# Two cross-attention layers with quantised gated feed-forward and masked self-attention

A Trainium2 kernel in raw Bass, and a series of changes to it. Each change is traced through the code, then its result is given.

The kernel works through eight sequences of 256 tokens in four units of two. Phase A normalises tokens and context, runs cross-attention with four heads, a quantised gated feed-forward, and cross-attention with eight heads, and stores `qkv` and `xb` to DRAM scratch. Phase B reloads them and runs sixteen-head attention and the output projection. PSUM is a ring of four slots: the PE adds to `psum_filled` with each job it fills, and the engine that empties a slot adds to that slot's `slot_taken`. Each engine runs its own stream, and named semaphores order SBUF buffers between engines and, through `link`, between vector instructions.

## The inputs

The reference program's inputs, by name, type and shape:

~~~text
x: float32 [8, 256, 256]
ctx_768: float32 [8, 256, 192]
mask_BxS2_bk0: bool [8, 256]
L0_xattn_ln_x_g: float32 [192]
L0_xattn_ln_x_b: float32 [192]
L0_xattn_ln_l_g: float32 [256]
L0_xattn_ln_l_b: float32 [256]
L0_xattn_qn_g: float32 [64]
L0_xattn_kn_g: float32 [64]
L0_xattn_Wq: float32 [256, 256]
L0_xattn_Wkv: float32 [512, 192]
L0_xattn_Wlkv: float32 [512, 256]
L0_xattn_Wo: float32 [256, 256]
L0_xattn_bo: float32 [256]
L0_ffn_w_gate: float32 [1024, 256]
L0_ffn_w_up: float32 [1024, 256]
L0_ffn_w_down: float32 [256, 1024]
L1_xattn_Wq: float32 [256, 512]
L1_xattn_Wk: float32 [192, 512]
L1_xattn_Wv: float32 [192, 512]
L1_xattn_Wo: float32 [512, 256]
L1_xattn_bo: float32 [256]
L1_ffn_g_info: float32 [12, 2, 256]
L1_ffn_W_qkv: float32 [256, 768]
L1_ffn_W_proj: float32 [256, 256]
L1_ffn_b_proj: float32 [256]
~~~

## The kernel

This version passes the check below. Parts that the changes do not touch are left out, as marked.

~~~python
from contextlib import ExitStack
import concourse.bass as bass
import numpy as np
from concourse import mybir
from concourse.alu_op_type import AluOpType as ALU
F32 = mybir.dt.float32
BF16 = mybir.dt.bfloat16
U8 = mybir.dt.uint8
ACT = mybir.ActivationFunctionType
X = mybir.AxisListType.X
P = 128
BATCH, SEQ, C, CTX = 8, 256, 256, 192
UB = 2
UNITS = BATCH // UB
QT = SEQ // P
TILES = UB * QT
CC = C // P
CTX1 = CTX - P
H1, H3, H4 = 4, 8, 16
D = 64
D4 = 16
G = 4
INNER = 1024
REG = 5
MASKED = 3.0e38
ROUND = 1.5 * 2.0 ** 23
SLOTS = 4
LN_EPS, RMS_EPS, Q_EPS = 1e-5, 1e-8, 1e-5
GX0, GX1, BX0, BX1, GL0, GL1, BL0, BL1, QG, KG = range(10)
BO1, BO3, BPROJ, GINFO = range(4)
def skewed(groups, key_tiles, max_jobs, extra):
    jobs = [("max", 0, n) for n in range(max_jobs)]
    for i in range(groups):
        if i + 1 < groups:
            jobs += [("max", i + 1, n) for n in range(max_jobs)]
        jobs += [(extra, i, 0)]
        jobs += [("scores", i, kt) for kt in range(key_tiles)]
        if i:
            jobs += [("pv", i - 1, 0)]
    return jobs + [("pv", groups - 1, 0)]
ATT1 = [("a1",) + j for j in skewed(UB, 4, 4, "shift")]
ATT3 = [("a3",) + j for j in skewed(UB * 2, 2, 2, "shift")]
JOBS_A = (
# ... lines 44 to 57 left out
    def maxima(i):
        head = [("qT4", i // per), ("kT4", i // per)] if i % per == 0 else []
        return head + [("max4", i, n) for n in range(QT)]
# ... lines 61 to 68 left out
JOBS_B = order_b()
GROUPS_B = UB * (H4 // G)
A1_GROUPS, A3_GROUPS = UB, UB * 2
SHIFTS_A = A1_GROUPS + A3_GROUPS
EXPS_A = A1_GROUPS * 4 + A3_GROUPS * 2
DVE_A, DVE_B = 50, 25
FENCES_A, FENCES_B = 4, UB
class Ring:
    def __init__(self, jobs, filled_before=0, freed_before=(0,) * SLOTS):
        self.at = {j: n for n, j in enumerate(jobs)}
        self.n = len(jobs)
        self.filled_before, self.freed_before = filled_before, freed_before
        self.per_slot = [len(range(s, self.n, SLOTS)) for s in range(SLOTS)]
    def slot(self, job):
        return self.at[job] % SLOTS
    def filled(self, u, job):
        return u * self.n + (self.filled_before + self.at[job] + 1)
    def free(self, u, job):
        s = self.slot(job)
        return u * self.per_slot[s] + (self.freed_before[s] + self.at[job] // SLOTS)
    def taken(self, u, job):
        return self.free(u, job) + 1
    def after(self, units):
        return (self.filled_before + units * self.n,
                tuple(f + units * p for f, p in zip(self.freed_before, self.per_slot)))
def build(nc, x, ctx_in, mask_row, mask_col, cols, rows, w1q, w1kv, w1lkv, w1o, wg, wu, wd,
# ... lines 95 to 97 left out
    qkv_dram = nc.dram_tensor("qkv_scratch", (UNITS, P, TILES, 3 * C), F32, kind="Internal").ap()
    xb_dram = nc.dram_tensor("xb_scratch", (UNITS, P, TILES, C), F32, kind="Internal").ap()
# ... lines 100 to 103 left out
    with es:
        def sb(name, shape, dt=F32, stack=None):
            return (stack or es).enter_context(nc.sbuf_tensor("sb_" + name, shape, dt))
        def sem(name):
            return es.enter_context(nc.semaphore(name))
        psum = es.enter_context(nc.psum_tensor("psum", [P, SLOTS, 1024], F32))
# ... lines 110 to 121 left out
        def sa(name, shape, dt=F32):
            return sb(name, shape, dt, ea)
# ... lines 124 to 159 left out
        KT = sa("KT", [P, 4 * UB * SEQ])
        KTb = sa("KTb", [P, 4 * UB * SEQ], BF16)
        V = sa("V", [P, 32, D + 1])
# ... lines 163 to 197 left out
        def sbb(name, shape, dt=F32):
            return sb(name, shape, dt, eb)
# ... lines 200 to 207 left out
        VV = sbb("VV", [P, TILES, H4, 2, D4 + 1])
# ... lines 209 to 220 left out
        eb.close()
        consts_in, w1_in, wf_in, w3_in = sem("consts_in"), sem("w1_in"), sem("wf_in"), sem("w3_in")
        x_in, ctx_loaded, row_in = sem("x_in"), sem("ctx_loaded"), sem("row_in")
        xb_stored, qkv_stored = sem("xb_stored"), sem("qkv_stored")
        qkvB_in, xB_in, out_stored = sem("qkvB_in"), sem("xB_in"), sem("out_stored")
        psum_filled = sem("psum_filled")
        slot_taken = [sem(f"slot_taken{s}") for s in range(SLOTS)]
        dve_step = sem("dve_step")
        pool_fence = sem("pool_fence")
        half_ready, consts_ready, zeros_ready = sem("half_ready"), sem("consts_ready"), sem("zeros_ready")
        weights_ready, wabs_ready, wmean_psum = sem("weights_ready"), sem("wabs_ready"), sem("wmean_psum")
        wmean_read, cols_ready = sem("wmean_read"), sem("cols_ready")
        gsum_ready, gpow_ready = sem("gsum_ready"), sem("gpow_ready")
        var_ready, rstd_ready = sem("var_ready"), sem("rstd_ready")
        xin_read, norm_ready, nctx_ready = sem("xin_read"), sem("norm_ready"), sem("nctx_ready")
        mask_ready, xb_ready = sem("mask_ready"), sem("xb_ready")
        sq_ready, ss_ready, rms_ready = sem("sq_ready"), sem("ss_ready"), sem("rms_ready")
        qk_ready, cast_ready = sem("qk_ready"), sem("cast_ready")
        shift_ready = sem("shift_ready")
        fq_ready, gate_scale, tanh_done = sem("fq_ready"), sem("gate_scale"), sem("tanh_done")
        hrnd_ready, hq_ready = sem("hrnd_ready"), sem("hq_ready")
        qkv_ready, prod_ready = sem("qkv_ready"), sem("prod_ready")
        ssim_ready, cos_ready, sims_ready = sem("ssim_ready"), sem("cos_ready"), sem("sims_ready")
        ext_ready, ext_all, masks_ready = sem("ext_ready"), sem("ext_all"), sem("masks_ready")
        zerosB_ready, qcol_ready = sem("zerosB_ready"), sem("qcol_ready")
        aug_ready, vv_ready = sem("aug_ready"), sem("vv_ready")
        kT4b_ready = sem("kT4b_ready")
        o4_ready = sem("o4_ready")
        block = es.enter_context(nc.Block())
        def kt1(c, b):
            return slice((c * UB + b) * 2 * SEQ, (c * UB + b + 1) * 2 * SEQ)
        def kt3(c, b):
            return slice(c * UB * SEQ + b * SEQ, c * UB * SEQ + (b + 1) * SEQ)
        def toks(b, t=None):
            return slice(b * SEQ, (b + 1) * SEQ) if t is None else slice((b * QT + t) * P, (b * QT + t + 1) * P)
        def bcast(ap, shape):
            return ap.to_broadcast(shape)
        def wait_taken(eng, ring, u, job):
            eng.wait_ge(slot_taken[ring.slot(job)], ring.taken(u, job))
        @block.sync
        def _(sp):
            sp.dma_start(ident[:, :], ident_in).then_inc(consts_in, 16)
            sp.dma_start(cols_sb[:, :], cols).then_inc(consts_in, 16)
            sp.dma_start(mask8[:, :], mask_col).then_inc(consts_in, 16)
            sp.dma_start(rows_sb[:, :, :], rows).then_inc(consts_in, 16)
            sp.dma_start(selb[:, :, :], sel_in).then_inc(consts_in, 16)
            sp.dma_start(ctx[:, :, :], ctx_t[0]).then_inc(ctx_loaded, 16)
            sp.dma_start(xin[:, :, :], x_t[0]).then_inc(x_in, 16)
            sp.dma_start(row8[:, :], mask_row[0]).then_inc(row_in, 16)
            sp.dma_start(w1c[:, 0, :], w1kv[0:P, :]).then_inc(w1_in, 16)
            sp.dma_start(w1c[0:CTX1, 1, :], w1kv[P:CTX, :]).then_inc(w1_in, 16)
            sp.dma_start(w1l[:, :, 0:C], w1q.rearrange("(c p) n -> p c n", p=P)).then_inc(w1_in, 16)
            sp.dma_start(w1l[:, :, C:3 * C], w1lkv.rearrange("(c p) n -> p c n", p=P)).then_inc(w1_in, 16)
            sp.dma_start(wo1[:, :, :], w1o.rearrange("(c p) n -> p c n", p=P)).then_inc(w1_in, 16)
            for s, w in zip(wstage, (wg, wu, wd)):
                sp.dma_start(s, w.rearrange("(c p) n -> p c n", p=P)).then_inc(wf_in, 16)
            sp.dma_start(wq3[:, :, :], w3q.rearrange("(c p) n -> p c n", p=P)).then_inc(w3_in, 16)
            for w, src in ((wk3, w3k), (wv3, w3v)):
                sp.dma_start(w[:, 0, :], src[0:P, :]).then_inc(w3_in, 16)
                sp.dma_start(w[0:CTX1, 1, :], src[P:CTX, :]).then_inc(w3_in, 16)
            sp.dma_start(wo3[:, :, :], w3o.rearrange("(c p) n -> p c n", p=P)).then_inc(w3_in, 16)
            sp.dma_start(w4[:, :, :], w4qkv.rearrange("(c p) n -> p c n", p=P)).then_inc(w3_in, 16)
            sp.dma_start(wp4[:, :, :], w4p.rearrange("(c p) n -> p c n", p=P)).then_inc(w3_in, 16)
            def store_a(u):
                sp.wait_ge(qkv_ready, u + 1)
                sp.dma_start(qkv_dram[u], qkv).then_inc(qkv_stored, 16)
                sp.wait_ge(xb_ready, u * 3 + 3)
                sp.dma_start(xb_dram[u], xb[:, :, :]).then_inc(xb_stored, 16)
            with sp.Fori(1, UNITS) as nxt:
                sp.wait_ge(nctx_ready, nxt)
                sp.wait_ge(psum_filled, nxt * ra.n + (ra.filled(0, ("ctxT",)) - ra.n))
                sp.dma_start(ctx[:, :, :], ctx_t[nxt]).then_inc(ctx_loaded, 16)
                sp.wait_ge(mask_ready, nxt)
                sp.wait_ge(xin_read, nxt)
                sp.wait_ge(xb_ready, nxt * 3 - 2)
                sp.dma_start(xin[:, :, :], x_t[nxt]).then_inc(x_in, 16)
                sp.dma_start(row8[:, :], mask_row[nxt]).then_inc(row_in, 16)
                store_a(nxt - 1)
            store_a(UNITS - 1)
            sp.wait_ge(qkv_stored, 16 * UNITS)
            sp.wait_ge(xb_stored, 16 * UNITS)
            sp.wait_ge(masks_ready, 1)
            sp.dma_start(qkvB[:, :, :], qkv_dram[0]).then_inc(qkvB_in, 16)
            sp.dma_start(xB[:, :, :], xb_dram[0]).then_inc(xB_in, 16)
            with sp.Fori(1, UNITS) as nxt:
                sp.wait_ge(aug_ready, nxt)
                sp.wait_ge(vv_ready, nxt)
                sp.dma_start(qkvB[:, :, :], qkv_dram[nxt]).then_inc(qkvB_in, 16)
                wait_taken(sp, rb, nxt - 1, ("proj",))
                sp.dma_start(out_t[nxt - 1], xo[:, :, :]).then_inc(out_stored, 16)
                sp.dma_start(xB[:, :, :], xb_dram[nxt]).then_inc(xB_in, 16)
            wait_taken(sp, rb, UNITS - 1, ("proj",))
            sp.dma_start(out_t[UNITS - 1], xo[:, :, :]).then_inc(out_stored, 16)
            sp.wait_ge(out_stored, 16 * UNITS)
        @block.gpsimd
        def _(pool):
            fences = [0, 0]
            def fence(u, in_b=0):
                pool.wait_ge(pool_fence, u * (FENCES_B if in_b else FENCES_A)
                             + (in_b * UNITS * FENCES_A + fences[in_b]))
                pool.tensor_tensor(scratch[:, 0:1], half[:, 0:1], half[:, 0:1], ALU.mult)\
                    .then_inc(pool_fence, 1)
                fences[in_b] += 1
# ... lines 324 to 332 left out
            with pool.Fori(0, UNITS) as u:
                def inverse_sd(event, row):
                    pool.wait_ge(var_ready, u * 6 + event + 1)
                    pool.tensor_tensor(rstd[:, row, :], mv[:, row, :, 1], half[:, 0:TILES],
                                       ALU.pow).then_inc(rstd_ready, 1)
                def add_row(src, row):
                    pool.tensor_tensor(xb[:, :, :], src[:, :, :],
                                       bcast(rows_sb[:, row:row + 1, :], [P, TILES, C]), ALU.add)\
                        .then_inc(xb_ready, 1)
                inverse_sd(0, 0)
                inverse_sd(1, 1)
# ... lines 344 to 350 left out
                    pool.tensor_tensor(sq[:, t, :, :], qk[:, t, :, :], qk[:, t, :, :], ALU.mult)\
                        .then_inc(sq_ready, 1)
                pool.wait_ge(ss_ready, u + 1)
                pool.tensor_tensor(ss[:, :, :], ss[:, :, :],
                                   half[:, 0:48].rearrange("p (t h) -> p t h", t=TILES), ALU.pow)\
                    .then_inc(rms_ready, 1)
                wait_taken(pool, ra, u, ("qT1",))
                fence(u)
                pool.tensor_copy(QTb[:, 0:2, :, :], QTt[:, 0:2, :, :])
                wait_taken(pool, ra, u, ("kcT1",))
                fence(u)
                pool.tensor_copy(KTb[:, :], KT[:, :]).then_inc(cast_ready, 1)
                inverse_sd(3, 0)
                wait_taken(pool, ra, u, ("k3", 1))
                fence(u)
                pool.tensor_copy(KTb[:, :], KT[:, :])
                wait_taken(pool, ra, u, ("down",))
                inverse_sd(4, 0)
                add_row(xcur, BO3)
                wait_taken(pool, ra, u, ("q3", 1))
                fence(u)
                pool.tensor_copy(QTb[:, :, :, :], QTt[:, :, :, :]).then_inc(cast_ready, 1)
                inverse_sd(5, 0)
                wait_taken(pool, ra, u, ("wo3",))
                add_row(xcur, BPROJ)
                pool.wait_ge(qkv_ready, u + 1)
                pool.tensor_tensor(prod, qkv[:, :, 0:C], qkv[:, :, 0:C], ALU.mult)
                pool.tensor_tensor(prod2, qkv[:, :, 0:C],
                                   bcast(rows_sb[:, GINFO:GINFO + 1, :], [P, TILES, C]),
                                   ALU.mult).then_inc(prod_ready, 1)
                pool.wait_ge(ssim_ready, u + 1)
                pool.tensor_tensor(ssim[:, 0, :, :], ssim[:, 0, :, :],
                                   half[:, :].rearrange("p (t h) -> p t h", t=TILES), ALU.pow)\
                    .then_inc(cos_ready, 1)
            assert fences[0] == FENCES_A
            pool.wait_ge(ext_ready, 1)
            pool.partition_all_reduce(mall[:, :], mm2[:, :], P, bass.bass_isa.ReduceOp.max)\
                .then_inc(ext_all, 1)
            pool.wait_ge(masks_ready, 1)
# ... lines 390 to 393 left out
            with pool.Fori(0, UNITS) as u:
                for b in range(UB):
                    wait_taken(pool, rb, u, ("kT4", b))
                    fence(u, 1)
                    pool.tensor_copy(KT4b[:, b, :, :, :], KT4[:, b, :, :, :]).then_inc(kT4b_ready, 1)
        @block.scalar
        def _(act):
# ... lines 401 to 408 left out
            with act.Fori(0, UNITS) as u:
                def take(job):
                    act.wait_ge(psum_filled, ra.filled(u, job))
                    return psum[:, ra.slot(job), :], slot_taken[ra.slot(job)]
                def col(n, r=slice(0, P)):
                    return cols_sb[r, n:n + 1]
# ... lines 415 to 442 left out
                for name, half_of in (("klT1", 1), ("kcT1", 0)):
                    slot, taken = take((name,))
                    keys = KT[:, :].rearrange("p (cb s n) -> p cb s n", s=2, n=SEQ)[:, :, half_of, :]
                    act.activation(keys, slot.rearrange("p (cb n) -> p cb n", n=SEQ), ACT.Copy,
                                   scale=col(KG)).then_inc(taken, 1)
                def exps(tag, i, kt):
                    slot, taken = take((tag, "scores", i, kt))
                    bias = {"bias": mbias[:, i * QT + kt:i * QT + kt + 1]} if tag == "a1" and kt < QT else {}
                    act.activation(probs[:, i % 2, kt, :], slot, ACT.Exp, **bias).then_inc(taken, 1)
                def copy_out(job, dst, n=1024):
                    slot, taken = take(job)
                    act.activation(dst, slot[:, 0:n], ACT.Copy).then_inc(taken, 1)
                def flat(ap):
                    return ap.rearrange("p a n -> p (a n)")
                act.wait_ge(mask_ready, u + 1)
                for tag, kind, i, n in ATT1:
                    if kind == "scores":
# ... lines 460 to 464 left out
                def tanh(t):
                    slot, _ = take(("gate", t))
                    act.activation(th[t % 2], slot, ACT.Tanh, scale=dgate[:, t:t + 1]).then_inc(tanh_done, 1)
                def quantised(t):
                    act.wait_ge(hrnd_ready, u * TILES + t + 1)
                    if t:
                        act.wait_ge(psum_filled, ra.filled(u, ("hT", t - 1)))
                    act.activation(hq[:, :], hrnd, ACT.Copy, bias=-ROUND).then_inc(hq_ready, 1)
                    slot, taken = take(("hT", t))
                    act.activation(hT[:, t, :, :].rearrange("p c n -> p (c n)"),
                                   slot.bitcast(BF16)[:, 0:1024], ACT.Copy).then_inc(taken, 1)
# ... lines 476 to 505 left out
            with act.Fori(0, UNITS) as u:
                def take(job):
                    act.wait_ge(psum_filled, rb.filled(u, job))
                    return psum[:, rb.slot(job), :], slot_taken[rb.slot(job)]
                act.wait_ge(qkvB_in, u * 16 + 16)
# ... lines 511 to 539 left out
        def _(pe):
# ... lines 541 to 546 left out
            with pe.Fori(0, UNITS) as u:
                def begin(job):
                    pe.wait_ge(slot_taken[ra.slot(job)], ra.free(u, job))
                    return psum[:, ra.slot(job), :]
                def transposes(slot, src, chunks, width=P):
                    for c in chunks:
                        for t in range(TILES):
                            last = pe.transpose(slot[0:width, c % 2 * 512 + t * P:c % 2 * 512 + t * P + P],
                                                src(t, c), ident[:, :])
                    return last
                def product(dst, lhs, rhs, n):
                    for c in range(n):
                        last = pe.matmul(dst, lhs(c), rhs(c), start=c == 0, stop=c == n - 1)
                    return last
# ... lines 561 to 586 left out
                pe.wait_ge(qk_ready, u + 1)
                for name, h0 in (("qT1", 0), ("klT1", 4), ("kcT1", 8)):
                    slot = begin((name,))
                    transposes(slot, lambda t, c: qk[:, t, h0 + 2 * c:h0 + 2 * c + 2, :].rearrange("p h d -> p (h d)"),
                               [0, 1]).then_inc(psum_filled, 1)
                def shift_T(i, first):
                    slot = begin(job)
                    pe.wait_ge(shift_ready, u * SHIFTS_A + first + i + 1)
                    for t in range(QT):
                        last = pe.transpose(slot.bitcast(BF16)[0:2 * G, t * P:t * P + P],
                                            mshift[:, i % 2, t, :], identb[:, :])
                    last.then_inc(psum_filled, 1)
                def scores(slot, i, c0, b, keys):
                    for c in range(2):
                        bank = slice(512 * c, 512 * c + 512)
                        for hp in range(2):
                            half_bank = slice(512 * c + SEQ * hp, 512 * c + SEQ * hp + SEQ)
                            pe.matmul(slot[:, half_bank], selb[:, 2 * c + hp, :], mT[:, :],
                                      start=hp == 0, stop=False, skip_group_check=True)
                        last = pe.matmul(slot[:, bank], keys(c0 + c), QTt[:, c0 + c, :, toks(b)],
                                         start=False, stop=True, skip_group_check=True)
                    last.then_inc(psum_filled, 1)
                def probs_v(slot, i, key_tiles, v):
                    for t in range(QT):
                        for h in range(G):
                            last = product(slot[:, 512 * t + h * (D + 1):512 * t + (h + 1) * (D + 1)],
                                           lambda kt: probs[:, i % 2, kt, h * SEQ + t * P:h * SEQ + t * P + P],
                                           lambda kt: v(kt, h), key_tiles)
                    last.then_inc(psum_filled, 1)
                pe.wait_ge(cast_ready, u * 2 + 1)
                pe.wait_ge(mask_ready, u + 1)
                for job in ATT1:
                    _, kind, i, n = job
# ... lines 620 to 627 left out
                        last.then_inc(psum_filled, 1)
                    elif kind == "shift":
                        shift_T(i, 0)
                    elif kind == "scores":
                        slot = begin(job)
                        wait_taken(pe, ra, u, ("a1", "shift", i, 0))
                        scores(slot, i, 0, i, lambda c: KT[:, kt1(c, i)][:, n * P:n * P + P])
                    else:
                        slot = begin(job)
                        wait_taken(pe, ra, u, ("a1", "scores", i, 3))
                        probs_v(slot, i, 4, lambda kt, h: V[:, (i * 4 + kt) * H1 + h, :])
                slot = begin(("oT1",))
                wait_taken(pe, ra, u, ("a1", "pv", A1_GROUPS - 1, 0))
                transposes(slot, lambda t, c: o[:, t, c * P:c * P + P], [0, 1]).then_inc(psum_filled, 1)
                slot = begin(("wo1",))
                wait_taken(pe, ra, u, ("oT1",))
                for t in range(TILES):
                    last = product(slot[:, t * C:t * C + C], lambda c: oT[:, c, t * P:t * P + P],
                                   lambda c: wo1[:, c, :], 2)
                last.then_inc(psum_filled, 1)
                slot = begin(("fT",))
                pe.wait_ge(fq_ready, u + 1)
# ... lines 650 to 654 left out
                pe.wait_ge(weights_ready, 1)
                wait_taken(pe, ra, u, ("fT",))
                def gate_up(t):
                    for name, w in (("gate", wgb), ("up", wub)):
                        slot = begin((name, t))
                        for n in range(2):
                            last = product(slot[:, 512 * n:512 * n + 512], lambda c: fT[:, c, t * P:t * P + P],
                                           lambda c: w[:, c, 512 * n:512 * n + 512], 2)
                        last.then_inc(psum_filled, 1)
                gate_up(0)
                for t in range(TILES):
                    if t + 1 < TILES:
                        gate_up(t + 1)
                    slot = begin(("hT", t))
                    pe.wait_ge(hq_ready, u * TILES + t + 1)
                    for c in range(8):
                        last = pe.transpose(slot.bitcast(BF16)[:, c * P:c * P + P], hq[:, c * P:c * P + P],
                                            identb[:, :])
                    last.then_inc(psum_filled, 1)
                slot = begin(("down",))
                for t in range(TILES):
                    wait_taken(pe, ra, u, ("hT", t))
# ... lines 677 to 680 left out
                for n in range(2):
                    slot = begin(("k3", n))
                    for c in range(2):
                        cols3 = slice((2 * n + c) * P, (2 * n + c + 1) * P)
# ... lines 685 to 702 left out
                for n in range(2):
                    slot = begin(("q3", n))
                    for k in range(2):
                        cols3 = slice((2 * n + k) * P, (2 * n + k + 1) * P)
# ... lines 707 to 710 left out
                for job in ATT3:
# ... lines 712 to 720 left out
                        last.then_inc(psum_filled, 1)
                    elif kind == "shift":
                        shift_T(i, A1_GROUPS)
                    elif kind == "scores":
                        slot = begin(job)
                        wait_taken(pe, ra, u, ("a3", "shift", i, 0))
                        scores(slot, i, 2 * g, b, lambda c: KT[:, kt3(c, b)][:, n * P:n * P + P])
                    else:
                        slot = begin(job)
                        wait_taken(pe, ra, u, ("a3", "scores", i, QT - 1))
                        probs_v(slot, i, QT, lambda kt, h: V[:, (b * QT + kt) * H3 + g * G + h, :])
                for n in range(2):
                    slot = begin(("oT3", n))
                    wait_taken(pe, ra, u, ("a3", "pv", A3_GROUPS - 1, 0))
                    transposes(slot, lambda t, c: o[:, t, c * P:c * P + P], [2 * n, 2 * n + 1])\
                        .then_inc(psum_filled, 1)
                slot = begin(("wo3",))
                wait_taken(pe, ra, u, ("oT3", 1))
                for t in range(TILES):
                    last = product(slot[:, t * C:t * C + C], lambda c: oT[:, c, t * P:t * P + P],
                                   lambda c: wo3[:, c, :], 4)
                last.then_inc(psum_filled, 1)
                slot = begin(("xT4",))
                pe.wait_ge(norm_ready, u * 3 + 3)
                transposes(slot, lambda t, c: norm[:, t, c * P:c * P + P], [0, 1]).then_inc(psum_filled, 1)
                wait_taken(pe, ra, u, ("xT4",))
                for t in range(TILES):
# ... lines 748 to 752 left out
            with pe.Fori(0, UNITS) as u:
                def begin(job):
                    pe.wait_ge(slot_taken[rb.slot(job)], rb.free(u, job))
                    return psum[:, rb.slot(job), :]
                pe.wait_ge(aug_ready, u + 1)
                pe.wait_ge(qcol_ready, u + 1)
                pe.wait_ge(vv_ready, u + 1)
                for job in JOBS_B:
# ... lines 761 to 763 left out
                    if kind in ("qT4", "kT4"):
                        src = q_aug if kind == "qT4" else k_aug
                        for c in range(4):
                            for t in range(QT):
                                last = pe.transpose(slot[:, c * SEQ + t * P:c * SEQ + t * P + P],
                                                    src[:, i * QT + t, c * G:c * G + G, :]
                                                    .rearrange("p h d -> p (h d)"), ident[:, :])
                    elif kind == "max4":
                        if job[2] == 0:
                            wait_taken(pe, rb, u, ("qT4", b))
                            pe.wait_ge(kT4b_ready, u * UB + b + 1)
                        for n in range(2):
                            last = pe.matmul(slot[:, 512 * n:512 * n + 512],
                                             qTb4[:, b, c, job[2] * P:job[2] * P + P],
                                             KT4b[:, b, c, 2 * n:2 * n + 2, :], start=True, stop=True)
                    elif kind == "qm":
                        wait_taken(pe, rb, u, ("max4", i, QT - 1))
                        for t in range(QT):
                            last = pe.transpose(slot[:, t * P:t * P + P],
                                                q_aug[:, b * QT + t, c * G:c * G + G, :]
                                                .rearrange("p h d -> p (h d)"), ident[:, :])
                    elif kind == "scores4":
                        wait_taken(pe, rb, u, ("qm", i))
                        kt = job[2]
                        for h in range(G):
                            last = pe.matmul(slot[:, h * SEQ:h * SEQ + SEQ], KT4[:, b, c, h, kt * P:kt * P + P],
                                             QTm[:, i % 2, :], start=True, stop=True)
                    elif kind == "pv4":
                        wait_taken(pe, rb, u, ("scores4", i, QT - 1))
                        w = 2 * (D4 + 1)
                        for t in range(QT):
                            for h in range(G):
                                for kt in range(QT):
                                    last = pe.matmul(
                                        slot[:, 512 * t + h * w:512 * t + (h + 1) * w],
                                        probsB[:, i % 2, kt, h * SEQ + t * P:h * SEQ + t * P + P],
                                        VV[:, b * QT + kt, c * G + h, :, :].rearrange("p s d -> p (s d)"),
                                        start=kt == 0, stop=kt == QT - 1)
                    elif kind == "oT4":
                        pe.wait_ge(o4_ready, u * GROUPS_B + GROUPS_B)
                        for c in range(2):
                            for t in range(TILES):
                                last = pe.transpose(slot[:, 512 * c + t * P:512 * c + t * P + P],
                                                    o4[:, t, c * P:c * P + P], ident[:, :])
                    else:
                        wait_taken(pe, rb, u, ("oT4",))
                        for t in range(TILES):
                            for c in range(2):
# ... lines 812 to 815 left out
        def _(dve):
            steps = [0, 0]
            def link0(ins):
                steps[0] += 1
                ins.then_inc(dve_step, 1)
                dve.wait_ge(dve_step, steps[0])
# ... lines 822 to 849 left out
            with dve.Fori(0, UNITS) as u:
                def link(ins):
                    steps[1] += 1
                    ins.then_inc(dve_step, 1)
                    dve.wait_ge(dve_step, u * DVE_A + (base + steps[1]))
                def take(job):
                    dve.wait_ge(psum_filled, ra.filled(u, job))
                    return psum[:, ra.slot(job), :], slot_taken[ra.slot(job)]
                def moments(src, row):
                    for t in range(TILES):
                        ins = dve.bn_stats(stats[:, row, t, :], src[:, t, :])
                    link(ins)
                    dve.memset(scratch[:, 1:2], 0.0)
                    for t in range(TILES):
                        ins = dve.bn_aggr(mv[:, row, t, :], stats[:, row, t, :])
                    link(ins)
                    dve.tensor_scalar(mv[:, row, :, 1], mv[:, row, :, 1], LN_EPS, None, ALU.add)\
                        .then_inc(var_ready, 1)
                def normalise(dst, src, event, row):
                    dve.wait_ge(rstd_ready, u * 6 + event + 1)
                    for t in range(TILES):
                        ins = dve.tensor_scalar(dst[:, t, :], src[:, t, :], mv[:, row, t, 0:1],
                                                rstd[:, row, t:t + 1], ALU.subtract, ALU.mult)
                    return ins
# ... lines 874 to 876 left out
                moments(xin, 1)
                dve.wait_ge(row_in, u * 16 + 16)
                dve.tensor_scalar(mbias[:, :], mask8[:, bass.ds(u * TILES, TILES)], -1.0, MASKED, ALU.add, ALU.mult)
                dve.tensor_scalar(mrow[:, :, 0:SEQ], row8[:, :].rearrange("p (b n) -> p b n", b=UB), -1.0, MASKED, ALU.add, ALU.mult)\
                    .then_inc(mask_ready, 1)
                normalise(nctx, ctx, 0, 0).then_inc(nctx_ready, 1)
                dve.wait_ge(psum_filled, u * ra.n)
# ... lines 884 to 939 left out
                attention(ATT1, lambda i: (i, 0))
                dve.wait_ge(xb_ready, u * 3 + 1)
                slot, taken = take(("wo1",))
                dve.tensor_tensor(xcur[:, :, :].rearrange("p t c -> p (t c)"),
# ... lines 944 to 947 left out
                def scale_of(row, ts):
                    link(dve.tensor_scalar(amax[:, row, ts], amax[:, row, ts], Q_EPS, None, ALU.max))
                    link(dve.reciprocal(qscale[:, row, ts], amax[:, row, ts]))
                    link(dve.tensor_scalar(qscale[:, row, ts], qscale[:, row, ts], 127.0, None, ALU.mult))
# ... lines 952 to 964 left out
                for t in range(TILES):
# ... lines 966 to 969 left out
                    wait_taken(dve, ra, u, ("gate", t))
                    slot, taken = take(("up", t))
                    dve.scalar_tensor_tensor(hid, hid, gain[:, one], slot, ALU.mult, ALU.mult).then_inc(taken, 1)
                    wait_taken(dve, ra, u, ("up", t))
                    link(dve.tensor_reduce(amax[:, 1, one], hid, X, ALU.max, apply_absolute_value=True))
                    scale_of(1, one)
                    dve.wait_ge(hq_ready, u * TILES + t)
                    dve.tensor_scalar(hrnd, hid, qscale[:, 1, one], ROUND, ALU.mult, ALU.add)\
                        .then_inc(hrnd_ready, 1)
                    dve.wait_ge(hrnd_ready, u * TILES + t + 1)
                link(dve.tensor_scalar(ddown[:, :], amax[:, 1, :], wmean[:, 2:3], 1.0 / 127.0, ALU.mult, ALU.mult))
                slot, taken = take(("down",))
                for t in range(TILES):
                    ins = dve.scalar_tensor_tensor(xcur[:, t, :], slot[:, t * C:t * C + C], ddown[:, t:t + 1],
                                                   xcur[:, t, :], ALU.mult, ALU.add)
                ins.then_inc(taken, 1)
                wait_taken(dve, ra, u, ("down",))
                moments(xcur, 0)
                normalise(norm, xcur, 4, 0).then_inc(norm_ready, 1)
                attention(ATT3, lambda i: (i // 2, i % 2 * G))
                dve.wait_ge(xb_ready, u * 3 + 2)
                slot, taken = take(("wo3",))
                dve.tensor_tensor(xcur[:, :, :].rearrange("p t c -> p (t c)"),
                                  xb[:, :, :].rearrange("p t c -> p (t c)"), slot, ALU.add).then_inc(taken, 1)
                wait_taken(dve, ra, u, ("wo3",))
                moments(xcur, 0)
                normalise(norm, xcur, 5, 0).then_inc(norm_ready, 1)
# ... lines 997 to 1001 left out
                link(dve.tensor_tensor(ssim[:, 0, :, :], ssim[:, 0, :, :], ssim[:, 1, :, :], ALU.mult))
                dve.tensor_reduce(sims[:, bass.ds(u * TILES, TILES)], ssim[:, 0, :, :], X, ALU.add)\
                    .then_inc(sims_ready, 1)
            assert steps[1] == DVE_A, steps
# ... lines 1006 to 1011 left out
            def link1(ins):
                count[0] += 1
                ins.then_inc(dve_step, 1)
                dve.wait_ge(dve_step, base + count[0])
# ... lines 1016 to 1033 left out
            with dve.Fori(0, UNITS) as u:
                def link(ins):
                    steps[1] += 1
                    ins.then_inc(dve_step, 1)
                    dve.wait_ge(dve_step, u * DVE_B + (base + steps[1]))
                def take(job):
                    dve.wait_ge(psum_filled, rb.filled(u, job))
                    return psum[:, rb.slot(job), :], slot_taken[rb.slot(job)]
                dve.wait_ge(psum_filled, u * rb.n + rb.filled_before)
                dve.memset(q_aug[:, :, :, D4:D4 + 1], 0.0).then_inc(qcol_ready, 1)
                link(dve.tensor_copy(msel[:, :, :], masks[:, :, bass.ds(u * TILES, TILES)]))
                dve.wait_ge(qkvB_in, u * 16 + 16)
                for t in range(TILES):
# ... lines 1047 to 1053 left out
                for job in JOBS_B:
                    if job[0] == "max4":
                        _, i, t = job
                        b, c = i // (H4 // G), i % (H4 // G)
# ... lines 1058 to 1061 left out
                    elif job[0] == "pv4":
# ... lines 1063 to 1076 left out
                        dve.tensor_tensor(tmp4[:, i % 2, :, :, :], outs[:, :, :, 0:D4],
                                          bcast(coef[:, i % 2, :, :].rearrange("p t (h o) -> p t h o", o=1),
                                                [P, QT, 2 * G, D4]), ALU.mult).then_inc(taken, 1)
                        wait_taken(dve, rb, u, job)
                        dve.tensor_tensor(
                            o4[:, b * QT:b * QT + QT, c * G * D4:(c + 1) * G * D4].rearrange("p t (h d) -> p t h d", d=D4),
# ... lines 1083 to 1089 left out
def kernel(**a):
    import concourse.bacc as bacc
    from concourse.bass_utils import run_bass_kernel_spmd
    def T(name):
        return np.ascontiguousarray(np.asarray(a[name]).T)
    def column(v):
        v = np.asarray(v)
        full = np.zeros((P * (-(-v.size // P)),), v.dtype)
        full[:v.size] = v
        return full.reshape(-1, P).T
    x = np.ascontiguousarray(np.asarray(a["x"]))
    mask = np.asarray(a["mask_BxS2_bk0"])
    f32 = x.dtype
    twice = lambda v: column(np.concatenate([np.asarray(v)] * 2))
    cols = np.concatenate([column(a["L0_xattn_ln_x_g"]), column(a["L0_xattn_ln_x_b"]),
                           column(a["L0_xattn_ln_l_g"]), column(a["L0_xattn_ln_l_b"]),
                           twice(a["L0_xattn_qn_g"]), twice(a["L0_xattn_kn_g"])], axis=1)
    g_info = np.asarray(a["L1_ffn_g_info"])[0, 0]
    rows = np.stack([np.asarray(a["L0_xattn_bo"]), np.asarray(a["L1_xattn_bo"]),
                     np.asarray(a["L1_ffn_b_proj"]), g_info])
    sel = np.zeros((2 * G, G, P), np.float32)
    for h in range(G):
        sel[h, h] = sel[G + h, h] = 1.0
    import ml_dtypes
    arrays = {
        "x": x,
        "ctx": np.ascontiguousarray(np.asarray(a["ctx_768"])),
        "mask_row": np.ascontiguousarray(mask.reshape(UNITS, 1, UB * SEQ)),
        "mask_col": np.ascontiguousarray(mask.reshape(UNITS * TILES, P).T),
        "cols": np.ascontiguousarray(cols),
        "rows": np.ascontiguousarray(np.broadcast_to(rows, (P,) + rows.shape)),
        "w1q": T("L0_xattn_Wq"), "w1kv": T("L0_xattn_Wkv"), "w1lkv": T("L0_xattn_Wlkv"), "w1o": T("L0_xattn_Wo"),
        "wg": T("L0_ffn_w_gate"), "wu": T("L0_ffn_w_up"), "wd": T("L0_ffn_w_down"),
        "w3q": np.ascontiguousarray(np.asarray(a["L1_xattn_Wq"])),
        "w3k": np.ascontiguousarray(np.asarray(a["L1_xattn_Wk"])),
        "w3v": np.ascontiguousarray(np.asarray(a["L1_xattn_Wv"])),
        "w3o": np.ascontiguousarray(np.asarray(a["L1_xattn_Wo"])),
        "w4qkv": np.ascontiguousarray(np.asarray(a["L1_ffn_W_qkv"])),
        "w4p": np.ascontiguousarray(np.asarray(a["L1_ffn_W_proj"])),
        "ident": np.eye(P, dtype=np.float32),
        "sel": sel.astype(ml_dtypes.bfloat16),
    }
    nc = bacc.Bacc("TRN2", target_bir_lowering=False, num_devices=1)
    args = [nc.dram_tensor(n, v.shape, mybir.dt.from_np(v.dtype), kind="ExternalInput").ap()
            for n, v in arrays.items()]
    out = nc.dram_tensor("out", (BATCH, SEQ, C), F32, kind="ExternalOutput").ap()
# ... lines 1136 to 1139 left out
~~~

## The check

Each version is built for the chip and then run in the instruction-level simulator with its race detector on. The run must end, and the outputs must be finite and agree with the reference within bounds. A version can fail by a data race (a PSUM bank conflict among them), a semaphore race, a deadlock, NaN or inf, wrong values, a read of memory that it has not written, or a refusal by the build. The simulator fills memory that was never written with NaN and refuses most reads of bytes that still belong to an earlier tile.

## Change 1, to the kernel above

~~~diff
--- before.py
+++ after.py
@@ -233,7 +233,7 @@
         gsum_ready, gpow_ready = sem("gsum_ready"), sem("gpow_ready")
         var_ready, rstd_ready = sem("var_ready"), sem("rstd_ready")
         xin_read, norm_ready, nctx_ready = sem("xin_read"), sem("norm_ready"), sem("nctx_ready")
-        mask_ready, xb_ready = sem("mask_ready"), sem("xb_ready")
+        mask_ready, xb_ready, x_ready = sem("mask_ready"), sem("xb_ready"), sem("x_ready")
         sq_ready, ss_ready, rms_ready = sem("sq_ready"), sem("ss_ready"), sem("rms_ready")
         qk_ready, cast_ready = sem("qk_ready"), sem("cast_ready")
         shift_ready = sem("shift_ready")
@@ -244,7 +244,7 @@
         ext_ready, ext_all, masks_ready = sem("ext_ready"), sem("ext_all"), sem("masks_ready")
         zerosB_ready, qcol_ready = sem("zerosB_ready"), sem("qcol_ready")
         aug_ready, vv_ready = sem("aug_ready"), sem("vv_ready")
-        kT4b_ready = sem("kT4b_ready")
+        kT4b_ready, negmax_ready = sem("kT4b_ready"), sem("negmax_ready")
         o4_ready = sem("o4_ready")
         block = es.enter_context(nc.Block())
         def kt1(c, b):
@@ -266,7 +266,7 @@
             sp.dma_start(selb[:, :, :], sel_in).then_inc(consts_in, 16)
             sp.dma_start(ctx[:, :, :], ctx_t[0]).then_inc(ctx_loaded, 16)
             sp.dma_start(xin[:, :, :], x_t[0]).then_inc(x_in, 16)
-            sp.dma_start(row8[:, :], mask_row[0]).then_inc(row_in, 16)
+            sp.dma_start(row8[:, :], mask_row[0:1, :]).then_inc(row_in, 16)
             sp.dma_start(w1c[:, 0, :], w1kv[0:P, :]).then_inc(w1_in, 16)
             sp.dma_start(w1c[0:CTX1, 1, :], w1kv[P:CTX, :]).then_inc(w1_in, 16)
             sp.dma_start(w1l[:, :, 0:C], w1q.rearrange("(c p) n -> p c n", p=P)).then_inc(w1_in, 16)
@@ -291,10 +291,10 @@
                 sp.wait_ge(psum_filled, nxt * ra.n + (ra.filled(0, ("ctxT",)) - ra.n))
                 sp.dma_start(ctx[:, :, :], ctx_t[nxt]).then_inc(ctx_loaded, 16)
                 sp.wait_ge(mask_ready, nxt)
+                sp.dma_start(row8[:, :], mask_row[bass.ds(nxt, 1), :]).then_inc(row_in, 16)
                 sp.wait_ge(xin_read, nxt)
                 sp.wait_ge(xb_ready, nxt * 3 - 2)
                 sp.dma_start(xin[:, :, :], x_t[nxt]).then_inc(x_in, 16)
-                sp.dma_start(row8[:, :], mask_row[nxt]).then_inc(row_in, 16)
                 store_a(nxt - 1)
             store_a(UNITS - 1)
             sp.wait_ge(qkv_stored, 16 * UNITS)
~~~

The change declares the semaphores `x_ready` and `negmax_ready`, takes the `row8` loads from `mask_row[0:1, :]` and `mask_row[bass.ds(nxt, 1), :]`, and issues the reload right after the wait on `mask_ready`. Two things are to be checked: whether both new slices of `mask_row` have a shape that the DMA into `row8[:, :]` accepts, and whether every read of `row8` for the previous unit is complete once `mask_ready` reaches `nxt`.

`mask_row` comes from `mask.reshape(UNITS, 1, UB * SEQ)`, so it is 4 x 1 x 512. The old source `mask_row[0]` is 1 x 512 and fills `row8[:, :]`, which is therefore one partition of 512 elements. `mask_row[0:1, :]` and `mask_row[bass.ds(nxt, 1), :]` are 1 x 1 x 512: the same 512 consecutive elements, starting at element 0 and `nxt * 512`. The extra dimension has size one and adds neither an element nor a step, so the DMA pairs 512 with 512.

In each unit the vector engine reads `row8` in the `tensor_scalar` that writes `mrow[:, :, 0:SEQ]`, and that instruction carries `.then_inc(mask_ready, 1)`. The Trainium skill's PSUM page states that an increment attached to an engine instruction fires on its completion. With one increment per unit, `sp.wait_ge(mask_ready, nxt)` passes once unit `nxt - 1` has finished reading, and the reload stands behind it.

`row_in` gains 16 before the loop and 16 in each of three passes. That is 64, and unit 3 asks for `3 * 16 + 16` = 64. The two new semaphores are only declared.

Verdict: it passes the check.

Result: the version passed the check.

## Change 2, to the kernel above

~~~diff
--- before.py
+++ after.py
@@ -244,7 +244,7 @@
         ext_ready, ext_all, masks_ready = sem("ext_ready"), sem("ext_all"), sem("masks_ready")
         zerosB_ready, qcol_ready = sem("zerosB_ready"), sem("qcol_ready")
         aug_ready, vv_ready = sem("aug_ready"), sem("vv_ready")
-        kT4b_ready = sem("kT4b_ready")
+        kT4b_ready, negmax_ready = sem("kT4b_ready"), sem("negmax_ready")
         o4_ready = sem("o4_ready")
         block = es.enter_context(nc.Block())
         def kt1(c, b):
@@ -357,16 +357,19 @@
                 wait_taken(pool, ra, u, ("qT1",))
                 fence(u)
                 pool.tensor_copy(QTb[:, 0:2, :, :], QTt[:, 0:2, :, :])
+                wait_taken(pool, ra, u, ("klT1",))
                 wait_taken(pool, ra, u, ("kcT1",))
                 fence(u)
                 pool.tensor_copy(KTb[:, :], KT[:, :]).then_inc(cast_ready, 1)
                 inverse_sd(3, 0)
+                wait_taken(pool, ra, u, ("k3", 0))
                 wait_taken(pool, ra, u, ("k3", 1))
                 fence(u)
                 pool.tensor_copy(KTb[:, :], KT[:, :])
                 wait_taken(pool, ra, u, ("down",))
                 inverse_sd(4, 0)
                 add_row(xcur, BO3)
+                wait_taken(pool, ra, u, ("q3", 0))
                 wait_taken(pool, ra, u, ("q3", 1))
                 fence(u)
                 pool.tensor_copy(QTb[:, :, :, :], QTt[:, :, :, :]).then_inc(cast_ready, 1)
@@ -731,10 +734,12 @@
                         probs_v(slot, i, QT, lambda kt, h: V[:, (b * QT + kt) * H3 + g * G + h, :])
                 for n in range(2):
                     slot = begin(("oT3", n))
-                    wait_taken(pe, ra, u, ("a3", "pv", A3_GROUPS - 1, 0))
+                    for i in range(UB * 2):
+                        wait_taken(pe, ra, u, ("a3", "pv", i, 0))
                     transposes(slot, lambda t, c: o[:, t, c * P:c * P + P], [2 * n, 2 * n + 1])\
                         .then_inc(psum_filled, 1)
                 slot = begin(("wo3",))
+                wait_taken(pe, ra, u, ("oT3", 0))
                 wait_taken(pe, ra, u, ("oT3", 1))
                 for t in range(TILES):
                     last = product(slot[:, t * C:t * C + C], lambda c: oT[:, c, t * P:t * P + P],
@@ -789,7 +794,8 @@
                             last = pe.matmul(slot[:, h * SEQ:h * SEQ + SEQ], KT4[:, b, c, h, kt * P:kt * P + P],
                                              QTm[:, i % 2, :], start=True, stop=True)
                     elif kind == "pv4":
-                        wait_taken(pe, rb, u, ("scores4", i, QT - 1))
+                        for kt in range(QT):
+                            wait_taken(pe, rb, u, ("scores4", i, kt))
                         w = 2 * (D4 + 1)
                         for t in range(QT):
                             for h in range(G):
@@ -1098,7 +1104,7 @@
         full[:v.size] = v
         return full.reshape(-1, P).T
     x = np.ascontiguousarray(np.asarray(a["x"]))
-    mask = np.asarray(a["mask_BxS2_bk0"])
+    mask = np.asarray(a["mask_BxS2_bk0"]).view(np.uint8)
     f32 = x.dtype
     twice = lambda v: column(np.concatenate([np.asarray(v)] * 2))
     cols = np.concatenate([column(a["L0_xattn_ln_x_g"]), column(a["L0_xattn_ln_x_b"]),
~~~

The change adds `slot_taken` waits for earlier jobs on the Pool engine and in the `oT3`, `wo3` and `pv4` steps of the PE, declares `negmax_ready`, and views the mask as `np.uint8`. Two things are to be checked: whether each added `slot_taken` count is reachable without the progress of the engine that waits for it, and whether the viewed mask keeps the shape and values that `mask_row` and `mask_col` need.

The Pool's new waits each stand directly before an old one: `("klT1",)` before `("kcT1",)`, `("k3", 0)` before `("k3", 1)`, `("q3", 0)` before `("q3", 1)`. No Pool instruction lies between the two, and the PE's loops fill the new job first, so its `psum_filled` threshold is the lower one. The PE's new waits name jobs that it has filled itself by then. The loop over `ATT3` ends before the `oT3` loop, both `oT3` fills precede `wo3`, and `pv4` reads `probsB` for every `kt`, so both `scores4` jobs lie ahead of it. In `ATT3`, `pv` 0 and 1 sit at positions 12 and 18. Jobs 16 and 22 reuse their slots, so `begin` has already waited for those two counts. `slot_taken` only rises, so an earlier job's count is never missed.

The mask has one byte per entry, 8 x 256. `.view(np.uint8)` keeps that shape and the bytes 0 and 1. Its 2048 entries reshape to 4 x 1 x 512 for `mask_row` and 16 x 128 for `mask_col`. `negmax_ready` is only declared.

Verdict: it passes the check.

Result: the version passed the check.

## Change 3, on top of change 1

~~~diff
--- before.py
+++ after.py
@@ -233,7 +233,7 @@
         gsum_ready, gpow_ready = sem("gsum_ready"), sem("gpow_ready")
         var_ready, rstd_ready = sem("var_ready"), sem("rstd_ready")
         xin_read, norm_ready, nctx_ready = sem("xin_read"), sem("norm_ready"), sem("nctx_ready")
-        mask_ready, xb_ready, x_ready = sem("mask_ready"), sem("xb_ready"), sem("x_ready")
+        mask_ready, xb_ready = sem("mask_ready"), sem("xb_ready")
         sq_ready, ss_ready, rms_ready = sem("sq_ready"), sem("ss_ready"), sem("rms_ready")
         qk_ready, cast_ready = sem("qk_ready"), sem("cast_ready")
         shift_ready = sem("shift_ready")
@@ -291,10 +291,10 @@
                 sp.wait_ge(psum_filled, nxt * ra.n + (ra.filled(0, ("ctxT",)) - ra.n))
                 sp.dma_start(ctx[:, :, :], ctx_t[nxt]).then_inc(ctx_loaded, 16)
                 sp.wait_ge(mask_ready, nxt)
-                sp.dma_start(row8[:, :], mask_row[bass.ds(nxt, 1), :]).then_inc(row_in, 16)
                 sp.wait_ge(xin_read, nxt)
                 sp.wait_ge(xb_ready, nxt * 3 - 2)
                 sp.dma_start(xin[:, :, :], x_t[nxt]).then_inc(x_in, 16)
+                sp.dma_start(row8[:, :], mask_row[nxt]).then_inc(row_in, 16)
                 store_a(nxt - 1)
             store_a(UNITS - 1)
             sp.wait_ge(qkv_stored, 16 * UNITS)
~~~

The change removes the declaration of `x_ready` and moves the in-loop `row8` load back behind the `xin` load, with source `mask_row[nxt]`, while the first load keeps `mask_row[0:1, :]`. Two things are to be checked: whether the reload of `row8` follows the last read of its previous contents, and whether `mask_row[0:1, :]` and `mask_row[nxt]` both have a shape that fits `row8[:, :]`.

The vector engine's `tensor_scalar` into `mrow[:, :, 0:SEQ]` reads `row8` and adds 1 to `mask_ready` on completion, once per unit. SP still meets `sp.wait_ge(mask_ready, nxt)` earlier in the same pass, so unit `nxt - 1` has been read before the moved load is issued. The load now also stands behind `xin_read` at `nxt` and `xb_ready` at `nxt * 3 - 2`. The latter is the first of three `xb_ready` counts of unit `nxt - 1`, a unit that needs no later `row_in` count. The `xin` load sits behind the same two waits, and the vector engine uses `xin` in `moments(xin, 1)` before it asks for `row_in`. So no circle arises, and 16 plus three times 16 meets the last demand of 64.

`mask_row` is 4 x 1 x 512. `mask_row[nxt]` is 1 x 512, the form of `row8[:, :]`. `mask_row[0:1, :]` is 1 x 1 x 512, the same 512 consecutive elements as `mask_row[0]` under one more dimension of size one, which adds no element. Dropping `x_ready` leaves no wait without its semaphore, because the version it starts from only declares it.

Verdict: it passes the check.

Result: the version passed the check.

## Change 4, on top of change 2

~~~diff
--- before.py
+++ after.py
@@ -233,7 +233,7 @@
         gsum_ready, gpow_ready = sem("gsum_ready"), sem("gpow_ready")
         var_ready, rstd_ready = sem("var_ready"), sem("rstd_ready")
         xin_read, norm_ready, nctx_ready = sem("xin_read"), sem("norm_ready"), sem("nctx_ready")
-        mask_ready, xb_ready = sem("mask_ready"), sem("xb_ready")
+        mask_ready, xb_ready, x_ready = sem("mask_ready"), sem("xb_ready"), sem("x_ready")
         sq_ready, ss_ready, rms_ready = sem("sq_ready"), sem("ss_ready"), sem("rms_ready")
         qk_ready, cast_ready = sem("qk_ready"), sem("cast_ready")
         shift_ready = sem("shift_ready")
@@ -291,10 +291,10 @@
                 sp.wait_ge(psum_filled, nxt * ra.n + (ra.filled(0, ("ctxT",)) - ra.n))
                 sp.dma_start(ctx[:, :, :], ctx_t[nxt]).then_inc(ctx_loaded, 16)
                 sp.wait_ge(mask_ready, nxt)
+                sp.dma_start(row8[:, :], mask_row[nxt]).then_inc(row_in, 16)
                 sp.wait_ge(xin_read, nxt)
                 sp.wait_ge(xb_ready, nxt * 3 - 2)
                 sp.dma_start(xin[:, :, :], x_t[nxt]).then_inc(x_in, 16)
-                sp.dma_start(row8[:, :], mask_row[nxt]).then_inc(row_in, 16)
                 store_a(nxt - 1)
             store_a(UNITS - 1)
             sp.wait_ge(qkv_stored, 16 * UNITS)
@@ -366,7 +366,7 @@
                 wait_taken(pool, ra, u, ("k3", 1))
                 fence(u)
                 pool.tensor_copy(KTb[:, :], KT[:, :])
-                wait_taken(pool, ra, u, ("down",))
+                pool.wait_ge(x_ready, u * 3 + 2)
                 inverse_sd(4, 0)
                 add_row(xcur, BO3)
                 wait_taken(pool, ra, u, ("q3", 0))
@@ -374,7 +374,7 @@
                 fence(u)
                 pool.tensor_copy(QTb[:, :, :, :], QTt[:, :, :, :]).then_inc(cast_ready, 1)
                 inverse_sd(5, 0)
-                wait_taken(pool, ra, u, ("wo3",))
+                pool.wait_ge(x_ready, u * 3 + 3)
                 add_row(xcur, BPROJ)
                 pool.wait_ge(qkv_ready, u + 1)
                 pool.tensor_tensor(prod, qkv[:, :, 0:C], qkv[:, :, 0:C], ALU.mult)
@@ -637,10 +637,12 @@
                         scores(slot, i, 0, i, lambda c: KT[:, kt1(c, i)][:, n * P:n * P + P])
                     else:
                         slot = begin(job)
-                        wait_taken(pe, ra, u, ("a1", "scores", i, 3))
+                        for kt in range(4):
+                            wait_taken(pe, ra, u, ("a1", "scores", i, kt))
                         probs_v(slot, i, 4, lambda kt, h: V[:, (i * 4 + kt) * H1 + h, :])
                 slot = begin(("oT1",))
-                wait_taken(pe, ra, u, ("a1", "pv", A1_GROUPS - 1, 0))
+                for i in range(UB):
+                    wait_taken(pe, ra, u, ("a1", "pv", i, 0))
                 transposes(slot, lambda t, c: o[:, t, c * P:c * P + P], [0, 1]).then_inc(psum_filled, 1)
                 slot = begin(("wo1",))
                 wait_taken(pe, ra, u, ("oT1",))
@@ -730,7 +732,8 @@
                         scores(slot, i, 2 * g, b, lambda c: KT[:, kt3(c, b)][:, n * P:n * P + P])
                     else:
                         slot = begin(job)
-                        wait_taken(pe, ra, u, ("a3", "scores", i, QT - 1))
+                        for kt in range(QT):
+                            wait_taken(pe, ra, u, ("a3", "scores", i, kt))
                         probs_v(slot, i, QT, lambda kt, h: V[:, (b * QT + kt) * H3 + g * G + h, :])
                 for n in range(2):
                     slot = begin(("oT3", n))
@@ -782,7 +785,7 @@
                                              qTb4[:, b, c, job[2] * P:job[2] * P + P],
                                              KT4b[:, b, c, 2 * n:2 * n + 2, :], start=True, stop=True)
                     elif kind == "qm":
-                        wait_taken(pe, rb, u, ("max4", i, QT - 1))
+                        pe.wait_ge(negmax_ready, u * GROUPS_B + i + 1)
                         for t in range(QT):
                             last = pe.transpose(slot[:, t * P:t * P + P],
                                                 q_aug[:, b * QT + t, c * G:c * G + G, :]
@@ -982,7 +985,6 @@
                     dve.wait_ge(hq_ready, u * TILES + t)
                     dve.tensor_scalar(hrnd, hid, qscale[:, 1, one], ROUND, ALU.mult, ALU.add)\
                         .then_inc(hrnd_ready, 1)
-                    dve.wait_ge(hrnd_ready, u * TILES + t + 1)
                 link(dve.tensor_scalar(ddown[:, :], amax[:, 1, :], wmean[:, 2:3], 1.0 / 127.0, ALU.mult, ALU.mult))
                 slot, taken = take(("down",))
                 for t in range(TILES):
~~~

The change puts some Pool and PE waits on `x_ready` and `negmax_ready`, adds PE waits on earlier `slot_taken` counts, moves the `row8` reload up, and drops a vector-engine wait on `hrnd_ready`. Two things are to be checked: whether the read of `hid` into `hrnd` is ordered before the next write of `hid`, and whether `x_ready` and `negmax_ready` receive the increments that their waits count.

In pass t, `dve.tensor_scalar(hrnd, hid, qscale[:, 1, one], ROUND, ALU.mult, ALU.add)` reads `hid` and adds 1 to `hrnd_ready`. It does not go through `link`, so the deleted `dve.wait_ge(hrnd_ready, u * TILES + t + 1)` was what counted it. In pass 1, `scalar_tensor_tensor(hid, hid, gain[:, one], slot, ...)` takes `hid` as an input, so `hid` is rewritten from tile 1's gate before that line. `dve.wait_ge(hq_ready, u * TILES + t)` would cover the read, but it comes after the rewrite. `tanh(t)` waits for `psum_filled` and, with two halves `th[t % 2]`, runs a tile ahead of `quantised`, so `tanh_done` carries no order either. The Trainium skill's VectorE page calls the flush between ops no visibility fence. The write of `hid` races with the read.

`x_ready` is introduced here with two waits and no increment: `u * 3 + 2` asks for 2 against 0. `negmax_ready` has none in either diff. The first `x_ready` wait parks the Pool before `inverse_sd(4, 0)`, which serves the vector engine after `("down",)`; the `negmax_ready` wait stands in the PE's phase B. Unit 0's gate loop comes earlier, so the race is met first.

Verdict: it fails with a data race.

Result: the version failed with a data race.

~~~text
RaceCondition: Single-core race (core 0)
WRITE(sb_sq) without proper synchronization with prior op READ(sb_sq) which is DVE instruction #124, but this WRITE is only synchronized with DVE instructions through #123.
Prior Instruction I-2478 : DVE TensorScalarPtr wait:S[hq_ready]>=R[DVE_tmp_2225] out=[dt.float32@sb_sq_set+1024:[[3072, 128], [1, 1024]]] in=[dt.float32@sb_sq_set:[[3072, 128], [1, 1024]], dt.float32@sb_qscale_set+4:[[8, 128], [1, 1]], 12582912] op0=AluOpType.mult reverse0=False op1=AluOpType.add reverse1=False apply_transpose=False is_tensor_scalar_addr=False is_scalar_tensor_tensor=False is_tensor_tensor_scan=False negate_second_output=False  update:S[hrnd_ready]++1
[cut]
~~~

## Change 5, to the kernel above

~~~diff
--- before.py
+++ after.py
@@ -976,7 +976,6 @@
                     dve.wait_ge(hq_ready, u * TILES + t)
                     dve.tensor_scalar(hrnd, hid, qscale[:, 1, one], ROUND, ALU.mult, ALU.add)\
                         .then_inc(hrnd_ready, 1)
-                    dve.wait_ge(hrnd_ready, u * TILES + t + 1)
                 link(dve.tensor_scalar(ddown[:, :], amax[:, 1, :], wmean[:, 2:3], 1.0 / 127.0, ALU.mult, ALU.mult))
                 slot, taken = take(("down",))
                 for t in range(TILES):
@@ -1098,7 +1097,7 @@
         full[:v.size] = v
         return full.reshape(-1, P).T
     x = np.ascontiguousarray(np.asarray(a["x"]))
-    mask = np.asarray(a["mask_BxS2_bk0"])
+    mask = np.asarray(a["mask_BxS2_bk0"]).view(np.uint8)
     f32 = x.dtype
     twice = lambda v: column(np.concatenate([np.asarray(v)] * 2))
     cols = np.concatenate([column(a["L0_xattn_ln_x_g"]), column(a["L0_xattn_ln_x_b"]),
~~~

The change removes the vector engine's wait on `hrnd_ready` at the end of each pass of the gate loop and views the mask as `np.uint8` on the host. Two things are to be checked: whether the instruction that reads `hid` and writes `hrnd` is ordered before the next writes to those buffers, and whether the viewed mask keeps the shape and values that `mask_row` and `mask_col` need.

`dve.tensor_scalar(hrnd, hid, qscale[:, 1, one], ROUND, ALU.mult, ALU.add)` reads `hid`, writes `hrnd` and adds 1 to `hrnd_ready`. For `hrnd`, pass 1 first waits for `hq_ready` at `u * TILES + 1`. `quantised(0)` gives that count after its own wait on `hrnd_ready` and its read of `hrnd`, so this buffer is ordered.

For `hid` the order differs. In pass 1, `scalar_tensor_tensor(hid, hid, gain[:, one], slot, ...)` takes `hid` as an input, so tile 1's gate value is written into it earlier in the pass, ahead of that `hq_ready` wait. The `tensor_scalar` is not passed to `link`, so `dve_step` does not count it. `tanh(t)` waits for `psum_filled` and, with two halves `th[t % 2]`, runs a tile ahead of `quantised`, so `tanh_done` says nothing about the `hrnd_ready` count of the tile before. The Trainium skill's VectorE page says the flush between ops is no visibility fence. No semaphore separates the read of `hid` from its next write, and the two race.

The mask view is harmless: one byte per entry stays 8 x 256 with 0 and 1, and reshapes to 4 x 1 x 512 and 16 x 128.

Verdict: it fails with a data race.

Result: the version failed with a data race.

~~~text
RaceCondition: Single-core race (core 0)
WRITE(sb_sq) without proper synchronization with prior op READ(sb_sq) which is DVE instruction #124, but this WRITE is only synchronized with DVE instructions through #123.
Prior Instruction I-2427 : DVE TensorScalarPtr wait:S[hq_ready]>=R[DVE_tmp_2174] out=[dt.float32@sb_sq_set+1024:[[3072, 128], [1, 1024]]] in=[dt.float32@sb_sq_set:[[3072, 128], [1, 1024]], dt.float32@sb_qscale_set+4:[[8, 128], [1, 1]], 12582912] op0=AluOpType.mult reverse0=False op1=AluOpType.add reverse1=False apply_transpose=False is_tensor_scalar_addr=False is_scalar_tensor_tensor=False is_tensor_tensor_scan=False negate_second_output=False  update:S[hrnd_ready]++1
[cut]
~~~

## Change 6, to the kernel above

~~~diff
--- before.py
+++ after.py
@@ -634,10 +634,12 @@
                         scores(slot, i, 0, i, lambda c: KT[:, kt1(c, i)][:, n * P:n * P + P])
                     else:
                         slot = begin(job)
-                        wait_taken(pe, ra, u, ("a1", "scores", i, 3))
+                        for kt in range(4):
+                            wait_taken(pe, ra, u, ("a1", "scores", i, kt))
                         probs_v(slot, i, 4, lambda kt, h: V[:, (i * 4 + kt) * H1 + h, :])
                 slot = begin(("oT1",))
-                wait_taken(pe, ra, u, ("a1", "pv", A1_GROUPS - 1, 0))
+                for i in range(UB):
+                    wait_taken(pe, ra, u, ("a1", "pv", i, 0))
                 transposes(slot, lambda t, c: o[:, t, c * P:c * P + P], [0, 1]).then_inc(psum_filled, 1)
                 slot = begin(("wo1",))
                 wait_taken(pe, ra, u, ("oT1",))
@@ -661,10 +663,8 @@
                             last = product(slot[:, 512 * n:512 * n + 512], lambda c: fT[:, c, t * P:t * P + P],
                                            lambda c: w[:, c, 512 * n:512 * n + 512], 2)
                         last.then_inc(psum_filled, 1)
-                gate_up(0)
-                for t in range(TILES):
-                    if t + 1 < TILES:
-                        gate_up(t + 1)
+                for t in range(TILES):
+                    gate_up(t)
                     slot = begin(("hT", t))
                     pe.wait_ge(hq_ready, u * TILES + t + 1)
                     for c in range(8):
@@ -727,14 +727,17 @@
                         scores(slot, i, 2 * g, b, lambda c: KT[:, kt3(c, b)][:, n * P:n * P + P])
                     else:
                         slot = begin(job)
-                        wait_taken(pe, ra, u, ("a3", "scores", i, QT - 1))
+                        for kt in range(QT):
+                            wait_taken(pe, ra, u, ("a3", "scores", i, kt))
                         probs_v(slot, i, QT, lambda kt, h: V[:, (b * QT + kt) * H3 + g * G + h, :])
                 for n in range(2):
                     slot = begin(("oT3", n))
-                    wait_taken(pe, ra, u, ("a3", "pv", A3_GROUPS - 1, 0))
+                    for i in range(UB * 2):
+                        wait_taken(pe, ra, u, ("a3", "pv", i, 0))
                     transposes(slot, lambda t, c: o[:, t, c * P:c * P + P], [2 * n, 2 * n + 1])\
                         .then_inc(psum_filled, 1)
                 slot = begin(("wo3",))
+                wait_taken(pe, ra, u, ("oT3", 0))
                 wait_taken(pe, ra, u, ("oT3", 1))
                 for t in range(TILES):
                     last = product(slot[:, t * C:t * C + C], lambda c: oT[:, c, t * P:t * P + P],
~~~

The change makes the PE run `gate_up(t)` directly before the `("hT", t)` transposes instead of one tile ahead, and adds `slot_taken` waits for earlier jobs around both attentions. Two things are to be checked: whether the PE fills the `gate`, `up` and `hT` jobs in the order by which `ra` numbers slots and `psum_filled` counts, and whether each added `slot_taken` count is reachable where the PE waits.

`Ring.filled` is a base for the unit plus a job's position plus one, and each PE fill adds 1 to `psum_filled`. In the kernel above the PE fills gate 0, up 0, gate 1, up 1, hT 0. With f for `("gate", 0)`, the thresholds are f + 1 for `("up", 0)`, f + 2 for `("gate", 1)` and f + 4 for `("hT", 0)`. The diff leaves this numbering alone. The PE now goes from `gate_up(0)` to `("hT", 0)` with `psum_filled` at f + 1. The slot, gate 0's, is free once that job is taken, and the PE stops at `pe.wait_ge(hq_ready, u * TILES + t + 1)`, 1 against 0 in unit 0.

`quantised(0)` gives that count on the scalar engine. With two halves `th[t % 2]`, `tanh(1)` is issued ahead of it, and the queue is strict FIFO. `tanh(1)` takes `("gate", 1)` and needs f + 2 against f + 1. The missing fill is the PE's next one, behind the `hq_ready` wait, so the circle is closed.

The added waits before `("oT1",)` name `scores` and `pv` jobs the PE has already filled, so they pass. Those around `ATT3` lie behind the stop.

Verdict: it deadlocks.

Result: the version deadlocked.

~~~text
DeadlockException: Deadlock detected!
simulate(): machine quiescent with 38 timeline(s) still parked — deadlock:
  core 0 I-1140: parked on DeviceAcquire { device: Engine { engine: PE, component: WAIT_STAGE }, role: OTHER, parts: DeviceParts { mask: 65535, mode: 0 } }
  core 0 I-1140: parked on SemWait { wait: SyncWait { sync_type: semaphore, id: 146, ant_name: Some("hq_ready"), wait_mode: sem_ge_reg, wait_value: None, wait_reg: Some("PE_tmp_1137") }, receive_overhead_ns: 29 }
  core 0 I-1141: parked on DeviceAcquire { device: Engine { engine: PE, component: WAIT_STAGE }, role: OTHER, parts: DeviceParts { mask: 65535, mode: 0 } }
  core 0 I-1142: parked on DeviceAcquire { device: Engine { engine: PE, component: WAIT_STAGE }, role: OTHER, parts: DeviceParts { mask: 65535, mode: 0 } }
[cut]
~~~
